# A change to a kernel

A Trainium2 kernel in raw Bass. Each change is traced through the code before it is run; then its result is given, and at the end why.

## The inputs

The reference program's inputs, by name, type and shape:

~~~text
x: float32 [32, 64, 1024]
itok_B_78_3631: int32 [32]
itok_B_0_23: int32 [32]
L0_cond_log_dt: float32 [64]
L0_cond_C: float32 [64, 64, 2]
L0_cond_log_A_real: float32 [64, 64]
L0_cond_A_imag: float32 [64, 64]
L0_cond_D: float32 [64]
L1_cond_W: float32 [1024, 1024]
L1_cond_b: float32 [1024]
L1_cond_lora_As: float32 [32, 1024, 16]
L1_cond_lora_Bs: float32 [32, 16, 1024]
~~~

## The kernel

This version passes the check below. Parts that the changes do not touch are left out, as marked.

~~~python
from contextlib import ExitStack
import concourse.bass as bass
from concourse import mybir
ALU = mybir.AluOpType
ACT = mybir.ActivationFunctionType
AX_X = mybir.AxisListType.X
F32 = mybir.dt.float32
F32R = mybir.dt.float32r
I32 = mybir.dt.int32
P = 128
B, H, L = 32, 64, 1024
N = 64
Q = 128
ND = L // Q
G = 8
NG = H // G
R = 16
SLOTS = 32
NT = B // 2
PI = 3.141592653589793
TWO_PI = 6.2831850
ROUND = 12582912.0
LOG2E = 1.4426950408889634
LN2_HI = 0.693359375
LN2_LO = -2.12194440e-4
NJ = Q + 1
MA, MB = 8, 16
C_J, C_EYE, C_REV, C_M2, C_OFF, C_OFFX, C_LPOS, C_EXP, C_BM, C_SEL, C_END = (
    0, 129, 257, 385, 449, 450, 451, 459, 483, 611, 613)
# ... lines 30 to 46 left out
def conv_then_lora(nc, xT, xB, par, dvec, lens, slots, wT, bias2, loraA, loraB, consts, out):
    kpad = nc.dram_tensor("kpad", [2, G, 2 * Q], F32, kind="Internal").ap()
    with ExitStack() as ctx:
        def sb(name, shape, dt=F32, stack=ctx):
            return stack.enter_context(nc.sbuf_tensor(name, shape, dt))
        def sem(name):
            return ctx.enter_context(nc.semaphore(name))
        x = sb("x", [P, H, ND * B])
        w_hi = sb("w_hi", [P, ND, L], F32R)
        before = ExitStack()
# ... lines 57 to 59 left out
        cst = sb("cst", [P, C_END])
        slot_ids = sb("slot_ids", [1, B], I32)
        credit = sb("credit", [1, 8])
        mask = sb("mask", [P, ND, B])
        one = ExitStack()
        modes = sb("modes", [P, H + G, MB + MA], stack=one)
        mag = sb("mag", [P, G, NJ], stack=one)
        turn = sb("turn", [P, G, NJ], stack=one)
        phase = sb("phase", [P, G, NJ], stack=one)
        exps = [sb(f"exps{u}", [P, G, Q], stack=one) for u in range(2)]
        exps_rev = sb("exps_rev", [P, G, NJ], stack=one)
        vin = sb("vin", [P, G, P], stack=one)
        rot = sb("rot", [P, G, 2, N], stack=one)
        hank = sb("hank", [P, G, Q], stack=one)
        toep = [sb(f"toep{u}", [P, G, Q], stack=one) for u in range(2)]
        st = [sb(f"st{u}", [P, G, ND - 1, B], stack=one) for u in range(2)]
        sa = sb("sa", [P, G, B], stack=one)
        sx = sb("sx", [P, G, B], stack=one)
        prm = exps[1][:].rearrange("p g j -> p (g j)")[:, 0:5 * H].rearrange("p (k h) -> p k h", k=5)
        freq = sb("freq", [P, H + G], stack=one)
        lam_own = sb("lam_own", [P, H], stack=one)
        lam_cross = sb("lam_cross", [P, H], stack=one)
# ... lines 82 to 86 left out
        zero = hank[0:2 * G, 0, :]
        one.close()
        two = ExitStack()
        a_raw = [sb(f"a_raw{u}", [P, 2, P], stack=two) for u in range(2)]
        b_raw = [sb(f"b_raw{u}", [2 * R, L], stack=two) for u in range(2)]
        xt = [sb(f"xt{u}", [P, ND, 2, H], stack=two) for u in range(2)]
        a_hi = [sb(f"a_hi{u}", [P, ND, 2 * R], F32R, stack=two) for u in range(2)]
        a_lo = [sb(f"a_lo{u}", [P, ND, 2 * R], F32R, stack=two) for u in range(2)]
        res = [sb(f"res{u}", [P, L], stack=two) for u in range(2)]
        h_f32 = sb("h_f32", [2 * R, P], stack=two)
        xs_hi = [sb(f"xs_hi{u}", [P, ND, P], F32R, stack=two) for u in range(2)]
        xs_lo = [sb(f"xs_lo{u}", [P, ND, P], F32R, stack=two) for u in range(2)]
        KB = 3 * 32 + 2
        b_stk = [sb(f"b_stk{u}", [KB, L], F32R, stack=two) for u in range(2)]
        h_stk = [sb(f"h_stk{u}", [KB, P], F32R, stack=two) for u in range(2)]
        bias = sb("bias", [KB, L], stack=two)
        bias_t = sb("bias_t", [KB, L], stack=two)
        zt = sb("zt", [P, ND, 2, H], stack=two)
        two.close()
        psU = ctx.enter_context(nc.psum_tensor("psU", [P, G, 256], F32))
        psY = ctx.enter_context(nc.psum_tensor("psY", [P, 2, 512], F32))
        psV = ctx.enter_context(nc.psum_tensor("psV", [P, 2, 512], F32))
# ... lines 109 to 116 left out
        flipped = sem("flipped")
# ... lines 118 to 120 left out
        act_param = sem("act_param")
        freq_ready = sem("freq_ready")
        lam_args = sem("lam_args")
        turn_ready = sem("turn_ready")
        whole_ready = sem("whole_ready")
        frac_ready = sem("frac_ready")
        sin_ready = sem("sin_ready")
# ... lines 128 to 130 left out
        rot_ready = sem("rot_ready")
# ... lines 132 to 135 left out
        u_ready = sem("u_ready")
        kcol_ready = sem("kcol_ready")
        k_turned = sem("k_turned")
        krow_ready = sem("krow_ready")
        scan_step = sem("scan_step")
        u_copied = sem("u_copied")
        pool_step = sem("pool_step")
        two_c = sem("two_c")
        y_ready = sem("y_ready")
        y_taken = sem("y_taken")
        mask_ready = sem("mask_ready")
        w_eye = sem("w_eye")
# ... lines 148 to 151 left out
        in_bias = sem("in_bias")
        in_xt = [sem(f"in_xt{u}") for u in range(2)]
        z_masked = sem("z_masked")
        x1_ready = sem("x1_ready")
        xs_hi_ready = sem("xs_hi_ready")
        xs_lo_ready = sem("xs_lo_ready")
        a_hi_ready = sem("a_hi_ready")
        a_lo_ready = sem("a_lo_ready")
# ... lines 160 to 164 left out
        out_taken = sem("out_taken")
        out_stored = [sem(f"out_stored{u}") for u in range(2)]
        STEPS = 5 * (ND - 2)
        YQ = G // 2
        def wait_layer1(eng):
            eng.wait_ge(y_taken, 2 + NG * YQ)
        def fraction(eng, q):
            eng.wait_ge(whole_ready, q + 1)
            eng.tensor_tensor(phase[:], turn[:], phase[:], ALU.subtract).then_inc(frac_ready, 1)
        def powers(eng, q, half):
            eng.wait_ge(sin_ready, q + 1)
            eng.wait_ge(mag_ready, q + 2)
            if not (isinstance(q, int) and q == 0):
                eng.wait_ge(v_made, q * 2 - 2 + half + 1)
                eng.wait_ge(fwd_ready, q * 2 - 2 + half + 1)
            rows = slice(4 * half, 4 * half + 4)
            eng.tensor_tensor(exps_rev[:, rows, :], phase[:, rows, :], mag[:, rows, :],
                              ALU.mult).then_inc(exps_ready, 1)
        block = ctx.enter_context(nc.Block())
        @block.sync
        def _(sp):
# ... lines 186 to 219 left out
            def load_xt(t, u):
                sp.dma_start(xt[u][:].rearrange("p d b h -> p (d b h)"), xB[bass.ds(t * P, P), :]).then_inc(in_xt[u], 16)
            def load_ab(t, u):
                for k in range(2):
                    s = sp.value_load(slot_ids[0:1, bass.ds(t * 2 + k, 1)], min_val=0, max_val=SLOTS - 1)
                    sp.dma_start(a_raw[u][:, k, :],
                                 loraA[bass.ds(s, 1)].rearrange("s p f -> (s p) f")).then_inc(in_a[u], 16)
                    sp.dma_start(b_raw[u][R * k:R * k + R, :],
                                 loraB[bass.ds(s, 1)].rearrange("s r f -> (s r) f")).then_inc(in_b[u], 16)
            sp.wait_ge(mag_ready, NG + 2)
            sp.wait_ge(sin_ready, NG + 1)
            for u in range(2):
                load_xt(u, u)
                load_ab(u, u)
            wait_layer1(sp)
            sp.dma_start(bias[3 * 32:KB, :], bias2).then_inc(in_bias, 16)
            def tile(t, u, last=False):
                if not last:
                    sp.wait_ge(a_lo_ready, t + 1)
                    sp.wait_ge(b_ready, t + 1)
                    load_ab(t + 2, u)
                    sp.wait_ge(xs_lo_ready, t + 1)
                    load_xt(t + 2, u)
                sp.wait_ge(out_taken, t * 2 + 4 + 2)
                sp.dma_start(out[bass.ds(t * P, P), :], res[u][:]).then_inc(out_stored[u], 16)
            with sp.Fori(0, NT // 2 - 1) as i:
                for u in range(2):
                    tile(i * 2 + u, u)
            for u in range(2):
                tile(NT - 2 + u, u, last=True)
            for u in range(2):
                sp.wait_ge(out_stored[u], 16 * (NT // 2 + 1))
        @block.tensor
        def _(pe):
            def make_v(q):
                pe.wait_ge(rot_ready, q + 1)
                for half in range(2):
                    pe.wait_ge(exps_ready, q * 2 + half + 1)
                    if not isinstance(q, int):
                        pe.wait_ge(toep_ready, q * 2 - 2 + half + 1)
                    elif q == 1:
                        pe.wait_ge(v_ready, half + 1)
                        if half == 0:
                            pe.wait_ge(krow_ready, 2)
                    for k in range(4):
                        c = 4 * half + k
                        mm = pe.matmul(psV[:, half, k * P:(k + 1) * P], exps_rev[:, c, 1:NJ],
                                       rot[:, c, :, :].rearrange("p a n -> p (a n)"), start=True, stop=True)
                    mm.then_inc(v_made, 1)
# ... lines 269 to 280 left out
            def turn_k(q):
                pe.wait_ge(kcol_ready, q + 1)
                if isinstance(q, int) and q == 1:
                    pe.wait_ge(toep_ready, 1)
                pe.matmul(psV[0:G, 0, 0:Q], kcol[:], cst[:, C_REV:C_REV + Q],
                          start=True, stop=True).then_inc(k_turned, 1)
# ... lines 287 to 294 left out
            def outputs(g, u):
                pe.wait_ge(toep_ready, g * 2 + 2)
                pe.wait_ge(fwd_ready, g * 2 + 2)
                for r in range(YQ):
                    pe.wait_ge(y_taken, g * YQ + r + 1)
                    for k in range(2):
                        c = 2 * r + k
                        pe.matmul(psY[:, r % 2, k * 256:(k + 1) * 256], toep[u][:, c, :],
                                  x[:, bass.ds(g * G + c, 1), :].rearrange("p a f -> p (a f)"),
                                  start=True, stop=False)
                        if c == 0:
                            pe.wait_ge(scan_step, g * STEPS + STEPS)
                        mm = pe.matmul(psY[:, r % 2, k * 256 + B:(k + 1) * 256], exps[u][:, c, :],
                                       st[u][:, c, :, :].rearrange("p d b -> p (d b)"), start=False, stop=True)
                    mm.then_inc(y_ready, 1)
            pe.wait_ge(in_small, 64)
            make_v(0)
            inject(0, 0, 0)
            turn_k(0)
            make_v(1)
# ... lines 315 to 328 left out
            def tile(t, u):
                acc = psU[:, 4 * u:4 * u + 4, :].rearrange("p a f -> p (a f)")
                hp = psY[0:2 * R, u, 0:P]
                pe.wait_ge(xs_lo_ready, t + 1)
                pe.wait_ge(a_lo_ready, t + 1)
                n = 0
                for c in range(ND):
                    for a, v in ((a_hi, xs_hi), (a_lo, xs_hi), (a_hi, xs_lo)):
                        mm = pe.matmul(hp, a[u][:, c, :], v[u][:, c, :],
                                       start=(n == 0), stop=(n == 3 * ND - 1))
                        n += 1
                mm.then_inc(h_ready, 1)
                pe.wait_ge(w_lo_ready, NG)
                pe.wait_ge(out_taken, t * 2 + 2)
                for half in range(2):
                    cols = slice(512 * half, 512 * half + 512)
                    for c in range(ND):
                        for v, w in ((xs_hi, w_hi), (xs_hi, w_lo), (xs_lo, w_hi)):
                            pe.matmul(acc[:, cols], v[u][:, c, :], w[:, c, cols],
                                      start=(c == 0 and w is w_hi and v is xs_hi), stop=False)
                    if half == 0:
                        pe.wait_ge(h_step, t * 4 + 4)
                        pe.wait_ge(b_ready, t + 1)
                    pe.matmul(acc[:, cols], h_stk[u][:, :], b_stk[u][:, cols],
                              start=False, stop=True).then_inc(out_ready, 1)
# ... lines 354 to 357 left out
        def _(act):
            def turns(q, part=range(G)):
                act.wait_ge(frac_ready, q)
                for c in part:
                    a = act.activation(turn[:, c, :], cst[:, C_J:C_J + NJ], ACT.Identity,
                                       bias=cst[:, C_OFF:C_OFF + 1], scale=freq[:, bass.ds(q * G + c, 1)])
                if c == G - 1:
                    a.then_inc(turn_ready, 1)
            def sines(q):
                act.wait_ge(frac_ready, q + 1)
                act.activation(phase[:], phase[:], ACT.Sin, scale=TWO_PI).then_inc(sin_ready, 1)
            def forward(q, u):
                for half in range(2):
                    act.wait_ge(exps_ready, q * 2 + half + 1)
                    if half == 0 and not isinstance(q, int):
                        act.wait_ge(y_ready, q * YQ - YQ)
                    rows = slice(4 * half, 4 * half + 4)
                    act.activation(exps[u][:, rows, :], exps_rev[:, rows, Q - 1::-1],
                                   ACT.Copy).then_inc(fwd_ready, 1)
            def copy_v(q):
                for half in range(2):
                    act.wait_ge(v_made, q * 2 + half + 1)
                    if not (isinstance(q, int) and q == 0):
                        act.wait_ge(u_ready, q * 2 - 2 + half + 1)
                        act.wait_ge(kcol_ready, q)
                    act.activation(vin[:, 4 * half:4 * half + 4, :].rearrange("p c s -> p (c s)"),
                                   psV[:, half, :], ACT.Copy).then_inc(v_ready, 1)
            def copy_u(q, u):
                for half in range(2):
                    act.wait_ge(u_ready, q * 2 + half + 1)
                    if half == 0 and not isinstance(q, int):
                        act.wait_ge(y_ready, q * YQ - YQ)
                    rows = slice(4 * half, 4 * half + 4)
                    act.activation(st[u][:, rows, :, :].rearrange("p c d b -> p c (d b)"),
                                   psU[:, rows, 0:(ND - 1) * B], ACT.Copy).then_inc(u_copied, 1)
            def k_rows(q):
                act.wait_ge(k_turned, q + 1)
                if not (isinstance(q, int) and q == 0):
                    act.wait_ge(k_stored, q * 16)
                act.activation(krow[:, 1:Q], psV[0:G, 0, 1:Q], ACT.Copy).then_inc(krow_ready, 1)
                act.activation(krow[:, 0:1], psV[0:G, 0, 0:1], ACT.Identity,
                               bias=d_sb[:, bass.ds(q, 1)]).then_inc(krow_ready, 1)
            def copy_toep(q, u, half):
                act.wait_ge(flipped, q * 2 + half + 1)
                if half == 0 and not (isinstance(q, int) and q < 2):
                    act.wait_ge(y_ready, q * YQ - YQ)
                act.activation(toep[u][:, 4 * half:4 * half + 4, :].rearrange("p c j -> p (c j)"),
                               psV[:, half, :], ACT.Copy).then_inc(toep_ready, 1)
            def split_w(g):
                act.wait_ge(w_eye, g + 1)
                act.activation(w_hi[:, bass.ds(g, 1), :], w_raw[:, bass.ds(g, 1), :],
                               ACT.Copy).then_inc(w_hi_ready, 1)
            def take_y(g, r):
                act.wait_ge(y_ready, g * YQ + r + 1)
                act.activation(x[:, bass.ds(g * G + 2 * r, 2), :],
                               psY[:, r % 2, :].rearrange("p (a f) -> p a f", a=2), ACT.Copy).then_inc(y_taken, 1)
# ... lines 414 to 424 left out
            forward(0, 0)
            sines(1)
            copy_v(0)
            turns(2)
            copy_u(0, 0)
            k_rows(0)
            forward(1, 1)
            copy_v(1)
            sines(2)
            copy_u(1, 1)
            for half in range(2):
                copy_toep(0, 0, half)
            with act.Fori(0, 3) as i:
                for u in range(2):
                    g = i * 2 + u
                    k_rows(g + 1)
                    turns(g + 3, range(0, G // 2))
                    take_y(g, 0)
                    turns(g + 3, range(G // 2, G))
                    take_y(g, 1)
                    take_y(g, 2)
                    split_w(g)
                    take_y(g, 3)
                    for half in range(2):
                        copy_toep(g + 1, 1 - u, half)
                    sines(g + 3)
                    copy_v(g + 2)
                    forward(g + 2, u)
                    copy_u(g + 2, u)
            k_rows(7)
# ... lines 455 to 457 left out
            for half in range(2):
                copy_toep(7, 1, half)
            split_w(7)
            for r in range(YQ):
                take_y(7, r)
            def split_x(t, u):
                act.wait_ge(out_ready, t * 2 + 2)
                act.wait_ge(x1_ready, t + 1)
                act.activation(xs_hi[u][:].rearrange("p d f -> p (d f)"),
                               xt[u][:].rearrange("p d b h -> p (d b h)"), ACT.Copy).then_inc(xs_hi_ready, 1)
            def split_a(t, u, i):
                act.wait_ge(in_a[u], i * 32 + 32)
                act.activation(a_hi[u][:].rearrange("p c (k r) -> p c k r", k=2),
                               a_raw[u][:].rearrange("p k (c r) -> p c k r", r=R), ACT.Copy).then_inc(a_hi_ready, 1)
            def take(t, u, i):
                for half in range(2):
                    act.wait_ge(out_ready, t * 2 + 4 + half + 1)
                    if half == 0:
                        act.wait_ge(out_stored[u], i * 16 + 16)
                    act.activation(res[u][:, 512 * half:512 * half + 512],
                                   psU[:, 4 * u + 2 * half:4 * u + 2 * half + 2, :].rearrange("p a f -> p (a f)"),
                                   ACT.Copy).then_inc(out_taken, 1)
            wait_layer1(act)
            split_x(0, 0)
            split_a(0, 0, 0)
            with act.Fori(0, NT // 2 - 1) as i:
                for u in range(2):
                    t = i * 2 + u
                    split_x(t + 1, 1 - u)
# ... lines 487 to 493 left out
        def _(dve):
            count = [0]
            def step(ins):
                mark(ins)
                dve.wait_ge(dve_step, count[0])
            def mark(ins):
                count[0] += 1
                ins.then_inc(dve_step, 1)
            tmp = st[1][:].rearrange("p g d b -> p (g d b)")
            def col(k, n=1):
                return tmp[:, k * H:(k + n) * H]
            def whole(q):
                dve.wait_ge(turn_ready, q + 1)
                if not (isinstance(q, int) and q == 0):
                    dve.wait_ge(exps_ready, q * 2)
                dve.tensor_scalar(phase[:], turn[:], ROUND, -ROUND, ALU.add, ALU.add).then_inc(whole_ready, 1)
            def sum_k(q):
                dve.wait_ge(v_ready, q * 2 + 2)
                if not (isinstance(q, int) and q == 0):
                    dve.wait_ge(k_turned, q)
                dve.tensor_reduce(kcol[:], vin[:, :, 0:N], AX_X, ALU.add).then_inc(kcol_ready, 1)
            def scan(q, u, fillers):
                base = q * STEPS
                fillers = list(fillers)
                def fill():
                    piece = fillers.pop(0) if fillers else None
                    if piece:
                        piece[0](*piece[1:])
                s = st[u]
                own = lam_own[:, bass.ds(q * G, G)].unsqueeze(2).to_broadcast([P, G, B])
                cross = lam_cross[:, bass.ds(q * G, G)].unsqueeze(2).to_broadcast([P, G, B])
                dve.wait_ge(u_copied, q * 2 + 2)
                if not (isinstance(q, int) and q == 0):
                    dve.wait_ge(scan_step, base)
                for d in range(1, ND - 1):
                    done = base + 5 * (d - 1)
                    if d > 1:
                        fill()
                        dve.wait_ge(scan_step, done)
                    dve.tensor_tensor(sa[:], s[:, :, d - 1, :], own, ALU.mult).then_inc(scan_step, 1)
                    dve.tensor_tensor(sx[0:N], s[N:P, :, d - 1, :], cross[N:P], ALU.mult).then_inc(scan_step, 1)
                    dve.tensor_tensor(sx[N:P], s[0:N, :, d - 1, :], cross[0:N], ALU.mult).then_inc(scan_step, 1)
                    dve.wait_ge(scan_step, done + 1)
                    dve.tensor_tensor(s[:, :, d, :], s[:, :, d, :], sa[:], ALU.add).then_inc(scan_step, 1)
                    fill()
                    dve.wait_ge(scan_step, done + 4)
                    dve.tensor_tensor(s[:, :, d, :], s[:, :, d, :], sx[:], ALU.add).then_inc(scan_step, 1)
                while fillers:
                    fill()
# ... lines 543 to 578 left out
            step(dve.tensor_scalar(wh, args[:, 0:3 * H], ROUND, -ROUND, ALU.add, ALU.add))
            step(dve.tensor_tensor(args[:, 0:3 * H], args[:, 0:3 * H], wh, ALU.subtract))
            dve.tensor_scalar(args[:, 3 * H:4 * H], args[:, 2 * H:3 * H], 0.5, None, ALU.mult).then_inc(lam_args, 1)
            whole(0)
            fraction(dve, 0)
            om, em1 = col(15), col(16)
            dve.wait_ge(act_param, 1)
            step(dve.tensor_scalar(om, tanh, -1.0, 1.0, ALU.mult, ALU.add))
            step(dve.reciprocal(om, om))
            step(dve.scalar_tensor_tensor(em1, tanh, 2.0, om, ALU.mult, ALU.mult))
            den, wr, wi = col(22), col(24), col(26)
            dve.wait_ge(two_c, 3)
            step(dve.reciprocal(den, den))
            mark(dve.scalar_tensor_tensor(wr, wr, 2.0, den, ALU.mult, ALU.mult))
# ... lines 593 to 601 left out
            mark(dve.tensor_tensor(m1, nr, wr, ALU.mult))
            mark(dve.tensor_tensor(m2, ni, wi, ALU.mult))
            mark(dve.tensor_tensor(m3, nr, wi, ALU.mult))
            mark(dve.tensor_tensor(m4, ni, wr, ALU.mult))
            mark(dve.tensor_tensor(lam_own[:], s_own, eq, ALU.mult))
            step(dve.tensor_tensor(lam_cross[:], s_cross, eq, ALU.mult))
            dve.tensor_tensor(coef[0:N, 0:H, 0], m1[0:N, :], m2[0:N, :], ALU.subtract).then_inc(coef_ready, 1)
            dve.tensor_tensor(coef[0:N, 0:H, 1], m3[0:N, :], m4[0:N, :], ALU.add).then_inc(coef_ready, 1)
            dve.tensor_tensor(coef[N:P, 0:H, 0], m3[N:P, :], m4[N:P, :], ALU.add).then_inc(coef_ready, 1)
            dve.tensor_tensor(coef[N:P, 0:H, 1], m2[N:P, :], m1[N:P, :], ALU.subtract).then_inc(coef_ready, 1)
            powers(dve, 0, 0)
            powers(dve, 0, 1)
            dve.tensor_tensor(mask[:], cst[:, C_LPOS:C_LPOS + ND].unsqueeze(2).to_broadcast([P, ND, B]),
                              len_sb[:].unsqueeze(1).to_broadcast([P, ND, B]), ALU.is_lt).then_inc(mask_ready, 1)
            whole(1)
            fraction(dve, 1)
            powers(dve, 1, 0)
            powers(dve, 1, 1)
            sum_k(0)
            scan(0, 0, [None, None, (whole, 2), None, (sum_k, 1)])
            with dve.Fori(0, 3) as i:
                for u in range(2):
                    g = i * 2 + u
                    scan(g + 1, 1 - u, [None] * 3 + [(whole, g + 3)])
                    sum_k(g + 2)
            scan(7, 1, [])
            wait_layer1(dve)
            def make_x1(t, u, i):
                z = x[:].rearrange("p h (d b) -> p d b h", b=B)[:, :, bass.ds(t * 2, 2), :]
                m = mask[:, :, bass.ds(t * 2, 2)].unsqueeze(3).to_broadcast([P, ND, 2, H])
                dve.tensor_tensor(zt[:], z, m, ALU.mult).then_inc(z_masked, 1)
                dve.wait_ge(in_xt[u], i * 16 + 16)
                dve.wait_ge(z_masked, t + 1)
                dve.tensor_tensor(xt[u][:].rearrange("p d b h -> p (d b h)"),
                                  xt[u][:].rearrange("p d b h -> p (d b h)"),
                                  zt[:].rearrange("p d b h -> p (d b h)"), ALU.add).then_inc(x1_ready, 1)
            def low_x(t, u):
                dve.wait_ge(xs_hi_ready, t + 1)
                dve.tensor_tensor(xs_lo[u][:].rearrange("p d f -> p (d f)"),
                                  xt[u][:].rearrange("p d b h -> p (d b h)"),
                                  xs_hi[u][:].rearrange("p d f -> p (d f)").bitcast(F32),
                                  ALU.subtract).then_inc(xs_lo_ready, 1)
            def low_a(t, u):
                dve.wait_ge(a_hi_ready, t + 1)
                dve.tensor_tensor(a_lo[u][:].rearrange("p c (k r) -> p c k r", k=2),
                                  a_raw[u][:].rearrange("p k (c r) -> p c k r", r=R),
                                  a_hi[u][:].bitcast(F32).rearrange("p c (k r) -> p c k r", k=2),
                                  ALU.subtract).then_inc(a_lo_ready, 1)
            def stack_b(t, u, i):
                dve.wait_ge(in_b[u], i * 32 + 32)
                dve.wait_ge(out_ready, t * 2 + 2)
                dve.tensor_copy(b_stk[u][0:32, :], b_raw[u][:]).then_inc(b_hi_ready, 1)
                dve.tensor_copy(b_stk[u][32:64, :], b_raw[u][:]).then_inc(b_hi_ready, 1)
                dve.wait_ge(b_hi_ready, t * 2 + 2)
                dve.tensor_tensor(b_stk[u][64:96, :], b_raw[u][:], b_stk[u][0:32, :].bitcast(F32),
                                  ALU.subtract).then_inc(b_ready, 1)
            def stack_h(t, u):
# ... lines 659 to 664 left out
                dve.wait_ge(h_step, t * 4 + 3)
                dve.tensor_tensor(h_stk[u][32:64, :], h_f32[:], h_stk[u][0:32, :].bitcast(F32),
                                  ALU.subtract).then_inc(h_step, 1)
            dve.wait_ge(mask_ready, 1)
            make_x1(0, 0, 0)
            low_x(0, 0)
            low_a(0, 0)
            make_x1(1, 1, 0)
            for u in range(2):
                mark(dve.memset(h_stk[u][3 * 32:KB, :].bitcast(F32), 1.0))
            dve.wait_ge(in_bias, 16)
            rows = slice(3 * 32, KB)
            hi = b_stk[0][rows, :]
            step(dve.tensor_copy(hi, bias[rows, :]))
            step(dve.tensor_tensor(bias_t[rows, :], bias[rows, :], hi.bitcast(F32), ALU.subtract))
            step(dve.tensor_scalar(bias[rows, :], hi.bitcast(F32), cst[rows, C_SEL:C_SEL + 1], None, ALU.mult))
            for u in range(2):
                step(dve.scalar_tensor_tensor(b_stk[u][rows, :], bias_t[rows, :], cst[rows, C_SEL + 1:C_SEL + 2],
                                              bias[rows, :], ALU.mult, ALU.add))
            stack_b(0, 0, 0)
            with dve.Fori(0, NT // 2 - 1) as i:
                for u in range(2):
                    t = i * 2 + u
                    stack_h(t, u)
# ... lines 689 to 698 left out
        def _(pool):
            def magnitude(q):
                if not (isinstance(q, int) and q == 0):
                    pool.wait_ge(exps_ready, q * 2)
                else:
                    pool.wait_ge(modes_ready, 1)
                t = modes[:, bass.ds(q * G, G), :]
                pool.tensor_tensor(mag[:, :, 0:Q].rearrange("p c (m n) -> p c m n", m=MA),
                                   t[:, :, MB:MB + MA].unsqueeze(3).to_broadcast([P, G, MA, MB]),
                                   t[:, :, 0:MB].unsqueeze(2).to_broadcast([P, G, MA, MB]),
                                   ALU.mult).then_inc(mag_ready, 1)
            def rotation(q):
                if not (isinstance(q, int) and q == 0):
                    pool.wait_ge(v_made, q * 2)
                else:
                    pool.wait_ge(coef_ready, 4)
                pool.tensor_tensor(rot[:].rearrange("p c a n -> p (c a) n"),
                                   cst[:, C_M2:C_M2 + N].unsqueeze(1).to_broadcast([P, 2 * G, N]),
                                   coef[:, bass.ds(q * G, G), :].rearrange("p c a -> p (c a)").unsqueeze(2)
                                   .to_broadcast([P, 2 * G, N]), ALU.mult).then_inc(rot_ready, 1)
            def eye_w(g):
                pool.wait_ge(in_w, g * 16 + 16)
                d = w_raw[:, bass.ds(g, 1), bass.ds(g * Q, Q)]
                pool.tensor_tensor(d, d, cst[:, C_EYE:C_EYE + P].unsqueeze(1), ALU.add).then_inc(w_eye, 1)
            def low_w(g):
                pool.wait_ge(w_hi_ready, g + 1)
                pool.tensor_tensor(w_lo[:, bass.ds(g, 1), :], w_raw[:, bass.ds(g, 1), :], w_hi[:, bass.ds(g, 1), :].bitcast(F32),
                                   ALU.subtract).then_inc(w_lo_ready, 1)
            pool.memset(credit[0:1, 0:1], 0.0).then_inc(y_taken, 2)
            pool.memset(credit[0:1, 1:2], 0.0).then_inc(out_ready, 4)
            pool.memset(credit[0:1, 2:3], 0.0).then_inc(out_taken, 4)
            pool.memset(credit[0:1, 3:4], 0.0).then_inc(out_stored[0], 16)
            pool.memset(credit[0:1, 4:5], 0.0).then_inc(out_stored[1], 16)
            tmp = st[1][:].rearrange("p g d b -> p (g d b)")
            pool.wait_ge(in_small, 64)
            pool.wait_ge(freq_ready, 2)
            for c in range(G):
                ins = pool.tensor_scalar(turn[:, c, :], cst[:, C_J:C_J + NJ], freq[:, c:c + 1],
                                         cst[:, C_OFF:C_OFF + 1], ALU.mult, ALU.add)
            ins.then_inc(turn_ready, 1)
            def col(k):
                return tmp[:, k * H:(k + 1) * H]
            are, aim, cr, ci = col(6), prm[:, 2, :], prm[:, 3, :], prm[:, 4, :]
# ... lines 742 to 745 left out
            pool.tensor_tensor(col(22), col(22), col(23), ALU.add).then_inc(two_c, 1)
            pool.tensor_tensor(col(24), col(24), col(25), ALU.add).then_inc(two_c, 1)
            pool.tensor_tensor(col(26), col(26), col(27), ALU.subtract).then_inc(two_c, 1)
            for q in range(2):
                magnitude(q)
                rotation(q)
            magnitude(2)
            fraction(pool, 2)
            rotation(2)
            with pool.Fori(0, 3) as i:
                for u in range(2):
                    g = i * 2 + u
                    eye_w(g)
                    powers(pool, g + 2, 0)
                    powers(pool, g + 2, 1)
                    magnitude(g + 3)
                    fraction(pool, g + 3)
                    low_w(g)
                    rotation(g + 3)
            for g in range(6, 8):
                eye_w(g)
                low_w(g)
def kernel(**inputs):
    import numpy as np
    import concourse.bacc as bacc
# ... lines 771 to 793 left out
    args = [nc.dram_tensor(n, v.shape, mybir.dt.from_np(v.dtype), kind="ExternalInput").ap()
            for n, v in arrays.items()]
    out = nc.dram_tensor("out", (B * H, L), F32, kind="ExternalOutput").ap()
# ... lines 797 to 800 left out
~~~

## The check

Each version is built for the chip and then run in the instruction-level simulator with its race detector on. The run must end, and the outputs must be finite and agree with the reference within bounds. A version can fail by a data race, a semaphore race, a deadlock, NaN or inf, wrong values, a read of memory that it has not written, or a refusal by the build. The simulator fills memory that was never written with NaN and refuses most reads of bytes that still belong to an earlier tile.

## Change 1, to the kernel above

~~~diff
--- before.py
+++ after.py
@@ -17,6 +17,7 @@
 R = 16
 SLOTS = 32
 NT = B // 2
+WARM = 20
 PI = 3.141592653589793
 TWO_PI = 6.2831850
 ROUND = 12582912.0
@@ -66,13 +67,15 @@
         mag = sb("mag", [P, G, NJ], stack=one)
         turn = sb("turn", [P, G, NJ], stack=one)
         phase = sb("phase", [P, G, NJ], stack=one)
-        exps = [sb(f"exps{u}", [P, G, Q], stack=one) for u in range(2)]
         exps_rev = sb("exps_rev", [P, G, NJ], stack=one)
         vin = sb("vin", [P, G, P], stack=one)
         rot = sb("rot", [P, G, 2, N], stack=one)
         hank = sb("hank", [P, G, Q], stack=one)
-        toep = [sb(f"toep{u}", [P, G, Q], stack=one) for u in range(2)]
-        st = [sb(f"st{u}", [P, G, ND - 1, B], stack=one) for u in range(2)]
+        exps, toep, st = [], [], []
+        for u in range(2):
+            exps.append(sb(f"exps{u}", [P, G, Q], stack=one))
+            toep.append(sb(f"toep{u}", [P, G, Q], stack=one))
+            st.append(sb(f"st{u}", [P, G, ND - 1, B], stack=one))
         sa = sb("sa", [P, G, B], stack=one)
         sx = sb("sx", [P, G, B], stack=one)
         prm = exps[1][:].rearrange("p g j -> p (g j)")[:, 0:5 * H].rearrange("p (k h) -> p k h", k=5)
@@ -87,21 +90,23 @@
         zero = hank[0:2 * G, 0, :]
         one.close()
         two = ExitStack()
+        KB = 3 * 32 + 2
         a_raw = [sb(f"a_raw{u}", [P, 2, P], stack=two) for u in range(2)]
         b_raw = [sb(f"b_raw{u}", [2 * R, L], stack=two) for u in range(2)]
         xt = [sb(f"xt{u}", [P, ND, 2, H], stack=two) for u in range(2)]
         a_hi = [sb(f"a_hi{u}", [P, ND, 2 * R], F32R, stack=two) for u in range(2)]
         a_lo = [sb(f"a_lo{u}", [P, ND, 2 * R], F32R, stack=two) for u in range(2)]
-        res = [sb(f"res{u}", [P, L], stack=two) for u in range(2)]
         h_f32 = sb("h_f32", [2 * R, P], stack=two)
-        xs_hi = [sb(f"xs_hi{u}", [P, ND, P], F32R, stack=two) for u in range(2)]
-        xs_lo = [sb(f"xs_lo{u}", [P, ND, P], F32R, stack=two) for u in range(2)]
-        KB = 3 * 32 + 2
-        b_stk = [sb(f"b_stk{u}", [KB, L], F32R, stack=two) for u in range(2)]
         h_stk = [sb(f"h_stk{u}", [KB, P], F32R, stack=two) for u in range(2)]
         bias = sb("bias", [KB, L], stack=two)
+        b_stk = [sb(f"b_stk{u}", [KB, L], F32R, stack=two) for u in range(2)]
         bias_t = sb("bias_t", [KB, L], stack=two)
         zt = sb("zt", [P, ND, 2, H], stack=two)
+        xs_hi, xs_lo = [], []
+        for u in range(2):
+            xs_hi.append(sb(f"xs_hi{u}", [P, ND, P], F32R, stack=two))
+            xs_lo.append(sb(f"xs_lo{u}", [P, ND, P], F32R, stack=two))
+        res = [sb(f"res{u}", [P, L], stack=two) for u in range(2)]
         two.close()
         psU = ctx.enter_context(nc.psum_tensor("psU", [P, G, 256], F32))
         psY = ctx.enter_context(nc.psum_tensor("psY", [P, 2, 512], F32))
@@ -121,6 +126,7 @@
         act_param = sem("act_param")
         freq_ready = sem("freq_ready")
         lam_args = sem("lam_args")
+        lam_ready = sem("lam_ready")
         turn_ready = sem("turn_ready")
         whole_ready = sem("whole_ready")
         frac_ready = sem("frac_ready")
@@ -138,6 +144,7 @@
         k_turned = sem("k_turned")
         krow_ready = sem("krow_ready")
         scan_step = sem("scan_step")
+        crossed = sem("crossed")
         u_copied = sem("u_copied")
         pool_step = sem("pool_step")
         two_c = sem("two_c")
@@ -153,6 +160,9 @@
         in_xt = [sem(f"in_xt{u}") for u in range(2)]
         z_masked = sem("z_masked")
         x1_ready = sem("x1_ready")
+        x1_first = sem("x1_first")
+        first_hi = sem("first_hi")
+        first_masked = sem("first_masked")
         xs_hi_ready = sem("xs_hi_ready")
         xs_lo_ready = sem("xs_lo_ready")
         a_hi_ready = sem("a_hi_ready")
@@ -165,7 +175,11 @@
         out_taken = sem("out_taken")
         out_stored = [sem(f"out_stored{u}") for u in range(2)]
         STEPS = 5 * (ND - 2)
+        HELPED = ND - 2
+        EARLY = H - G
         YQ = G // 2
+        def scan_base(q):
+            return 0 if isinstance(q, int) and q == 0 else q * STEPS - HELPED
         def wait_layer1(eng):
             eng.wait_ge(y_taken, 2 + NG * YQ)
         def fraction(eng, q):
@@ -231,7 +245,8 @@
             for u in range(2):
                 load_xt(u, u)
                 load_ab(u, u)
-            wait_layer1(sp)
+            sp.wait_ge(u_ready, 2 * NG)
+            sp.wait_ge(kcol_ready, NG)
             sp.dma_start(bias[3 * 32:KB, :], bias2).then_inc(in_bias, 16)
             def tile(t, u, last=False):
                 if not last:
@@ -240,15 +255,17 @@
                     load_ab(t + 2, u)
                     sp.wait_ge(xs_lo_ready, t + 1)
                     load_xt(t + 2, u)
-                sp.wait_ge(out_taken, t * 2 + 4 + 2)
-                sp.dma_start(out[bass.ds(t * P, P), :], res[u][:]).then_inc(out_stored[u], 16)
+                for half in range(2):
+                    sp.wait_ge(out_taken, t * 2 + 4 + half + 1)
+                    cols = slice(512 * half, 512 * half + 512)
+                    sp.dma_start(out[bass.ds(t * P, P), cols], res[u][:, cols]).then_inc(out_stored[u], 16)
             with sp.Fori(0, NT // 2 - 1) as i:
                 for u in range(2):
                     tile(i * 2 + u, u)
             for u in range(2):
                 tile(NT - 2 + u, u, last=True)
             for u in range(2):
-                sp.wait_ge(out_stored[u], 16 * (NT // 2 + 1))
+                sp.wait_ge(out_stored[u], 32 * (NT // 2 + 1))
         @block.tensor
         def _(pe):
             def make_v(q):
@@ -303,11 +320,15 @@
                                   x[:, bass.ds(g * G + c, 1), :].rearrange("p a f -> p (a f)"),
                                   start=True, stop=False)
                         if c == 0:
-                            pe.wait_ge(scan_step, g * STEPS + STEPS)
+                            pe.wait_ge(scan_step, scan_base(g) + STEPS - (HELPED if isinstance(g, int) and g == NG - 1 else 0)
+                                       if not (isinstance(g, int) and g == 0) else STEPS - HELPED)
                         mm = pe.matmul(psY[:, r % 2, k * 256 + B:(k + 1) * 256], exps[u][:, c, :],
                                        st[u][:, c, :, :].rearrange("p d b -> p (d b)"), start=False, stop=True)
                     mm.then_inc(y_ready, 1)
             pe.wait_ge(in_small, 64)
+            pe.wait_ge(lam_args, 1)
+            for _ in range(WARM):
+                pe.matmul(psV[:, 0, 0:256], cst[:, C_EYE:C_EYE + P], cst[:, 0:256], start=True, stop=True)
             make_v(0)
             inject(0, 0, 0)
             turn_k(0)
@@ -425,12 +446,11 @@
             forward(0, 0)
             sines(1)
             copy_v(0)
-            turns(2)
             copy_u(0, 0)
             k_rows(0)
+            sines(2)
             forward(1, 1)
             copy_v(1)
-            sines(2)
             copy_u(1, 1)
             for half in range(2):
                 copy_toep(0, 0, half)
@@ -438,17 +458,19 @@
                 for u in range(2):
                     g = i * 2 + u
                     k_rows(g + 1)
-                    turns(g + 3, range(0, G // 2))
+                    split_w(g)
+                    turns(g + 3, range(0, 1))
                     take_y(g, 0)
-                    turns(g + 3, range(G // 2, G))
+                    turns(g + 3, range(1, 4))
                     take_y(g, 1)
+                    turns(g + 3, range(4, 7))
                     take_y(g, 2)
-                    split_w(g)
+                    turns(g + 3, range(7, 8))
                     take_y(g, 3)
                     for half in range(2):
                         copy_toep(g + 1, 1 - u, half)
+                    copy_v(g + 2)
                     sines(g + 3)
-                    copy_v(g + 2)
                     forward(g + 2, u)
                     copy_u(g + 2, u)
             k_rows(7)
@@ -458,11 +480,10 @@
             for half in range(2):
                 copy_toep(7, 1, half)
             split_w(7)
-            for r in range(YQ):
-                take_y(7, r)
+            take_y(7, 0)
             def split_x(t, u):
                 act.wait_ge(out_ready, t * 2 + 2)
-                act.wait_ge(x1_ready, t + 1)
+                act.wait_ge(x1_ready, t)
                 act.activation(xs_hi[u][:].rearrange("p d f -> p (d f)"),
                                xt[u][:].rearrange("p d b h -> p (d b h)"), ACT.Copy).then_inc(xs_hi_ready, 1)
             def split_a(t, u, i):
@@ -473,13 +494,20 @@
                 for half in range(2):
                     act.wait_ge(out_ready, t * 2 + 4 + half + 1)
                     if half == 0:
-                        act.wait_ge(out_stored[u], i * 16 + 16)
+                        act.wait_ge(out_stored[u], i * 32 + 32)
                     act.activation(res[u][:, 512 * half:512 * half + 512],
                                    psU[:, 4 * u + 2 * half:4 * u + 2 * half + 2, :].rearrange("p a f -> p (a f)"),
                                    ACT.Copy).then_inc(out_taken, 1)
-            wait_layer1(act)
-            split_x(0, 0)
+            def split_first(rows, count):
+                act.wait_ge(x1_first, count)
+                act.activation(xs_hi[0][:].rearrange("p d (b h) -> p d b h", b=2)[:, :, :, rows],
+                               xt[0][:, :, :, rows], ACT.Copy).then_inc(first_hi, 1)
             split_a(0, 0, 0)
+            take_y(7, 1)
+            split_first(slice(0, EARLY), 1)
+            take_y(7, 2)
+            take_y(7, 3)
+            split_first(slice(EARLY, H), 2)
             with act.Fori(0, NT // 2 - 1) as i:
                 for u in range(2):
                     t = i * 2 + u
@@ -512,8 +540,9 @@
                 if not (isinstance(q, int) and q == 0):
                     dve.wait_ge(k_turned, q)
                 dve.tensor_reduce(kcol[:], vin[:, :, 0:N], AX_X, ALU.add).then_inc(kcol_ready, 1)
-            def scan(q, u, fillers):
-                base = q * STEPS
+            def scan(q, u, fillers, helped=False):
+                base = scan_base(q)
+                size = 4 if helped else 5
                 fillers = list(fillers)
                 def fill():
                     piece = fillers.pop(0) if fillers else None
@@ -526,17 +555,20 @@
                 if not (isinstance(q, int) and q == 0):
                     dve.wait_ge(scan_step, base)
                 for d in range(1, ND - 1):
-                    done = base + 5 * (d - 1)
+                    done = base + size * (d - 1)
                     if d > 1:
                         fill()
                         dve.wait_ge(scan_step, done)
                     dve.tensor_tensor(sa[:], s[:, :, d - 1, :], own, ALU.mult).then_inc(scan_step, 1)
                     dve.tensor_tensor(sx[0:N], s[N:P, :, d - 1, :], cross[N:P], ALU.mult).then_inc(scan_step, 1)
-                    dve.tensor_tensor(sx[N:P], s[0:N, :, d - 1, :], cross[0:N], ALU.mult).then_inc(scan_step, 1)
+                    if not helped:
+                        dve.tensor_tensor(sx[N:P], s[0:N, :, d - 1, :], cross[0:N], ALU.mult).then_inc(scan_step, 1)
                     dve.wait_ge(scan_step, done + 1)
                     dve.tensor_tensor(s[:, :, d, :], s[:, :, d, :], sa[:], ALU.add).then_inc(scan_step, 1)
                     fill()
-                    dve.wait_ge(scan_step, done + 4)
+                    dve.wait_ge(scan_step, done + size - 1)
+                    if helped:
+                        dve.wait_ge(crossed, (HELPED if q else 0) + d)
                     dve.tensor_tensor(s[:, :, d, :], s[:, :, d, :], sx[:], ALU.add).then_inc(scan_step, 1)
                 while fillers:
                     fill()
@@ -579,13 +611,13 @@
             step(dve.tensor_scalar(wh, args[:, 0:3 * H], ROUND, -ROUND, ALU.add, ALU.add))
             step(dve.tensor_tensor(args[:, 0:3 * H], args[:, 0:3 * H], wh, ALU.subtract))
             dve.tensor_scalar(args[:, 3 * H:4 * H], args[:, 2 * H:3 * H], 0.5, None, ALU.mult).then_inc(lam_args, 1)
-            whole(0)
-            fraction(dve, 0)
             om, em1 = col(15), col(16)
             dve.wait_ge(act_param, 1)
             step(dve.tensor_scalar(om, tanh, -1.0, 1.0, ALU.mult, ALU.add))
             step(dve.reciprocal(om, om))
             step(dve.scalar_tensor_tensor(em1, tanh, 2.0, om, ALU.mult, ALU.mult))
+            whole(0)
+            fraction(dve, 0)
             den, wr, wi = col(22), col(24), col(26)
             dve.wait_ge(two_c, 3)
             step(dve.reciprocal(den, den))
@@ -602,15 +634,15 @@
             mark(dve.tensor_tensor(m1, nr, wr, ALU.mult))
             mark(dve.tensor_tensor(m2, ni, wi, ALU.mult))
             mark(dve.tensor_tensor(m3, nr, wi, ALU.mult))
-            mark(dve.tensor_tensor(m4, ni, wr, ALU.mult))
-            mark(dve.tensor_tensor(lam_own[:], s_own, eq, ALU.mult))
-            step(dve.tensor_tensor(lam_cross[:], s_cross, eq, ALU.mult))
+            step(dve.tensor_tensor(m4, ni, wr, ALU.mult))
             dve.tensor_tensor(coef[0:N, 0:H, 0], m1[0:N, :], m2[0:N, :], ALU.subtract).then_inc(coef_ready, 1)
             dve.tensor_tensor(coef[0:N, 0:H, 1], m3[0:N, :], m4[0:N, :], ALU.add).then_inc(coef_ready, 1)
             dve.tensor_tensor(coef[N:P, 0:H, 0], m3[N:P, :], m4[N:P, :], ALU.add).then_inc(coef_ready, 1)
             dve.tensor_tensor(coef[N:P, 0:H, 1], m2[N:P, :], m1[N:P, :], ALU.subtract).then_inc(coef_ready, 1)
             powers(dve, 0, 0)
             powers(dve, 0, 1)
+            dve.tensor_tensor(lam_own[:], s_own, eq, ALU.mult).then_inc(lam_ready, 1)
+            dve.tensor_tensor(lam_cross[:], s_cross, eq, ALU.mult).then_inc(lam_ready, 1)
             dve.tensor_tensor(mask[:], cst[:, C_LPOS:C_LPOS + ND].unsqueeze(2).to_broadcast([P, ND, B]),
                               len_sb[:].unsqueeze(1).to_broadcast([P, ND, B]), ALU.is_lt).then_inc(mask_ready, 1)
             whole(1)
@@ -618,20 +650,39 @@
             powers(dve, 1, 0)
             powers(dve, 1, 1)
             sum_k(0)
-            scan(0, 0, [None, None, (whole, 2), None, (sum_k, 1)])
+            whole(2)
+            fraction(dve, 2)
+            dve.wait_ge(lam_ready, 2)
+            scan(0, 0, [None, None, None, None, None, (sum_k, 1)], helped=True)
             with dve.Fori(0, 3) as i:
                 for u in range(2):
                     g = i * 2 + u
-                    scan(g + 1, 1 - u, [None] * 3 + [(whole, g + 3)])
+                    scan(g + 1, 1 - u, [None] * 5 + [(whole, g + 3)])
                     sum_k(g + 2)
-            scan(7, 1, [])
-            wait_layer1(dve)
+            scan(7, 1, [], helped=True)
+            def x1_early(rows, n, taken):
+                dve.wait_ge(y_taken, taken)
+                z = x[:].rearrange("p h (d b) -> p d b h", b=B)[:, :, 0:2, rows]
+                m = mask[:, :, 0:2].unsqueeze(3).to_broadcast([P, ND, 2, rows.stop - rows.start])
+                dve.tensor_tensor(zt[:, :, :, rows], z, m, ALU.mult).then_inc(first_masked, 1)
+                dve.wait_ge(in_xt[0], 16)
+                dve.wait_ge(first_masked, n)
+                dve.tensor_tensor(xt[0][:, :, :, rows], xt[0][:, :, :, rows], zt[:, :, :, rows],
+                                  ALU.add).then_inc(x1_first, 1)
+            def low_early(rows, n, last=False):
+                dve.wait_ge(first_hi, n)
+                ins = dve.tensor_tensor(xs_lo[0][:].rearrange("p d (b h) -> p d b h", b=2)[:, :, :, rows],
+                                        xt[0][:, :, :, rows],
+                                        xs_hi[0][:].bitcast(F32).rearrange("p d (b h) -> p d b h", b=2)[:, :, :, rows],
+                                        ALU.subtract)
+                if last:
+                    ins.then_inc(xs_lo_ready, 1)
             def make_x1(t, u, i):
                 z = x[:].rearrange("p h (d b) -> p d b h", b=B)[:, :, bass.ds(t * 2, 2), :]
                 m = mask[:, :, bass.ds(t * 2, 2)].unsqueeze(3).to_broadcast([P, ND, 2, H])
                 dve.tensor_tensor(zt[:], z, m, ALU.mult).then_inc(z_masked, 1)
                 dve.wait_ge(in_xt[u], i * 16 + 16)
-                dve.wait_ge(z_masked, t + 1)
+                dve.wait_ge(z_masked, t)
                 dve.tensor_tensor(xt[u][:].rearrange("p d b h -> p (d b h)"),
                                   xt[u][:].rearrange("p d b h -> p (d b h)"),
                                   zt[:].rearrange("p d b h -> p (d b h)"), ALU.add).then_inc(x1_ready, 1)
@@ -665,23 +716,25 @@
                 dve.wait_ge(h_step, t * 4 + 3)
                 dve.tensor_tensor(h_stk[u][32:64, :], h_f32[:], h_stk[u][0:32, :].bitcast(F32),
                                   ALU.subtract).then_inc(h_step, 1)
-            dve.wait_ge(mask_ready, 1)
-            make_x1(0, 0, 0)
-            low_x(0, 0)
-            low_a(0, 0)
-            make_x1(1, 1, 0)
+            x1_early(slice(0, EARLY), 1, 2 + (NG - 1) * YQ)
             for u in range(2):
                 mark(dve.memset(h_stk[u][3 * 32:KB, :].bitcast(F32), 1.0))
             dve.wait_ge(in_bias, 16)
             rows = slice(3 * 32, KB)
             hi = b_stk[0][rows, :]
+            dve.wait_ge(flipped, 2 * NG)
             step(dve.tensor_copy(hi, bias[rows, :]))
             step(dve.tensor_tensor(bias_t[rows, :], bias[rows, :], hi.bitcast(F32), ALU.subtract))
             step(dve.tensor_scalar(bias[rows, :], hi.bitcast(F32), cst[rows, C_SEL:C_SEL + 1], None, ALU.mult))
             for u in range(2):
                 step(dve.scalar_tensor_tensor(b_stk[u][rows, :], bias_t[rows, :], cst[rows, C_SEL + 1:C_SEL + 2],
                                               bias[rows, :], ALU.mult, ALU.add))
+            low_early(slice(0, EARLY), 1)
+            low_a(0, 0)
+            x1_early(slice(EARLY, H), 2, 2 + NG * YQ)
             stack_b(0, 0, 0)
+            low_early(slice(EARLY, H), 2, last=True)
+            make_x1(1, 1, 0)
             with dve.Fori(0, NT // 2 - 1) as i:
                 for u in range(2):
                     t = i * 2 + u
@@ -727,15 +780,25 @@
             pool.memset(credit[0:1, 0:1], 0.0).then_inc(y_taken, 2)
             pool.memset(credit[0:1, 1:2], 0.0).then_inc(out_ready, 4)
             pool.memset(credit[0:1, 2:3], 0.0).then_inc(out_taken, 4)
-            pool.memset(credit[0:1, 3:4], 0.0).then_inc(out_stored[0], 16)
-            pool.memset(credit[0:1, 4:5], 0.0).then_inc(out_stored[1], 16)
+            pool.memset(credit[0:1, 3:4], 0.0).then_inc(out_stored[0], 32)
+            pool.memset(credit[0:1, 4:5], 0.0).then_inc(out_stored[1], 32)
             tmp = st[1][:].rearrange("p g d b -> p (g d b)")
+            def first_turns(q):
+                for c in range(G):
+                    ins = pool.tensor_scalar(turn[:, c, :], cst[:, C_J:C_J + NJ], freq[:, q * G + c:q * G + c + 1],
+                                             cst[:, C_OFF:C_OFF + 1], ALU.mult, ALU.add)
+                ins.then_inc(turn_ready, 1)
+            def help_scan(q, u):
+                pool.wait_ge(lam_ready, 2)
+                pool.wait_ge(u_copied, q * 2 + 2)
+                cross = lam_cross[0:N, q * G:q * G + G].unsqueeze(2).to_broadcast([N, G, B])
+                for d in range(1, ND - 1):
+                    if scan_base(q) + 4 * (d - 1) > 0:
+                        pool.wait_ge(scan_step, scan_base(q) + 4 * (d - 1))
+                    pool.tensor_tensor(sx[N:P], st[u][0:N, :, d - 1, :], cross, ALU.mult).then_inc(crossed, 1)
             pool.wait_ge(in_small, 64)
             pool.wait_ge(freq_ready, 2)
-            for c in range(G):
-                ins = pool.tensor_scalar(turn[:, c, :], cst[:, C_J:C_J + NJ], freq[:, c:c + 1],
-                                         cst[:, C_OFF:C_OFF + 1], ALU.mult, ALU.add)
-            ins.then_inc(turn_ready, 1)
+            first_turns(0)
             def col(k):
                 return tmp[:, k * H:(k + 1) * H]
             are, aim, cr, ci = col(6), prm[:, 2, :], prm[:, 3, :], prm[:, 4, :]
@@ -746,11 +809,16 @@
             pool.tensor_tensor(col(22), col(22), col(23), ALU.add).then_inc(two_c, 1)
             pool.tensor_tensor(col(24), col(24), col(25), ALU.add).then_inc(two_c, 1)
             pool.tensor_tensor(col(26), col(26), col(27), ALU.subtract).then_inc(two_c, 1)
-            for q in range(2):
-                magnitude(q)
-                rotation(q)
+            magnitude(0)
+            rotation(0)
+            magnitude(1)
+            pool.wait_ge(frac_ready, 2)
+            first_turns(2)
+            rotation(1)
+            pool.wait_ge(rot_ready, 2)
+            help_scan(0, 0)
+            pool.wait_ge(crossed, HELPED)
             magnitude(2)
-            fraction(pool, 2)
             rotation(2)
             with pool.Fori(0, 3) as i:
                 for u in range(2):
@@ -759,12 +827,16 @@
                     powers(pool, g + 2, 0)
                     powers(pool, g + 2, 1)
                     magnitude(g + 3)
+                    low_w(g)
                     fraction(pool, g + 3)
-                    low_w(g)
                     rotation(g + 3)
-            for g in range(6, 8):
-                eye_w(g)
-                low_w(g)
+            eye_w(6)
+            eye_w(7)
+            pool.wait_ge(w_eye, NG)
+            help_scan(7, 1)
+            pool.wait_ge(crossed, 2 * HELPED)
+            low_w(6)
+            low_w(7)
 def kernel(**inputs):
     import numpy as np
     import concourse.bacc as bacc
~~~

### Trace

1. The diff, hunk by hunk.
   - `WARM = 20` is a new constant.
   - Stack `one` now interleaves `exps`, `toep` and `st` per `u`. Stack `two` is reordered, with `bias` before `b_stk`, and with `xs_hi`/`xs_lo` and then `res` last.
   - New semaphores: `lam_ready`, `crossed`, `x1_first`, `first_hi`, `first_masked`.
   - `HELPED = 6`, `EARLY = 56` and `scan_base` are added.
   - SP: the wait before the bias load changes, and the output is stored in halves with `out_stored` in units of 32.
   - PE: the `scan_step` threshold of `outputs` changes, and warm-up matmuls into psV are added.
   - ACT: `turns(2)` is removed; `sines`, `split_w`, `turns` and `copy_v` are reordered. `split_x` waits `x1_ready, t`. `split_first` replaces `split_x(0, 0)`.
   - DVE: `scan` gains `helped`, `lam_*` moves, and `x1_early`/`low_early` replace `make_x1(0, 0, 0)` and `low_x(0, 0)`. The `z_masked` wait becomes `t`.
   - Pool: `first_turns(2)` and `help_scan` are added, and low_w moves ahead of fraction.

2. Scan counts. STEPS = 30. The helped scan 0 makes 4·6 = 24 increments, and `scan_base(1)` = 30−6 = 24. For g = 3, base is 84 and the end 114, which `scan_base(g) + STEPS` gives. For g = 7, base is 204, the scan adds 24, and PE waits 204+30−6 = 228. Inside a helped step, `done + size - 1` = done+3 covers sa, sx[0:N] and the first add. `crossed` is awaited at d, or at 6+d for scan 7. All agree.

3. Does `help_scan` overwrite `sx[N:P]` too early? For d = 2 of scan 0 Pool waits `scan_step` 4, which is the last add of d = 1, the reader of sx. For scan 7, d = 1, it waits 204, the end of scan 6. The operands are SBUF only, and both inputs start at partition 0; the output starts at 64. The Trainium skill does not say that a Pool output must start where its inputs do. `lam_ready` 2 orders `lam_cross` before its Pool read.

4. Startup order. `first_turns(2)` waits `frac_ready` 2, and fraction 1 was the last reader of `turn`. The count goes 1, 2, 3, and `whole(2)` waits 3. ACT now meets `sines(2)` before `forward(1, 1)`. It needs DVE's fraction 2, which needs powers 1 (v_made 2, fwd_ready 2, sin_ready 2) and sum_k 0 (v_ready 2). `forward(0)`, `sines(1)` and `copy_v(0)` all precede it on ACT. No cycle there.

5. ACT loop, g = 0. `split_w(0)` needs `eye_w(0)`, the first Pool work of the trip. `turns(3)` increments only in the part that holds c = 7. `sines(3)` needs fraction 3, behind `low_w(0)`, whose `w_hi_ready` comes from the earlier `split_w(0)`. For g = 5 the same chain reaches fraction 8. These waits are met.

6. Overlay bytes, from the common start of stacks one and two. modes 0–6912, mag to 11040, turn to 15168, phase to 19296, exps_rev to 23424, vin to 27520, rot to 31616, hank to 35712. exps0 to 39808, toep0 to 43904, st0 to 51072, exps1 to 55168. In stack two: bias 24064–28160, b_stk0 to 32256, b_stk1 to 36352, bias_t to 40448, zt to 44544, xs_hi0 to 48640, xs_lo0 to 52736.

7. Does `low_early` overwrite exps1 while `outputs(7)` reads it? xs_lo0 covers exps1 bytes 0–1664, which is c = 0 to 3. `first_hi` 1 follows `take_y(7, 1)`, which waits `y_ready` 30, after c = 3. zt and xs_hi0 cover toep0 and st0, whose last reader `outputs(6)` is over at `y_taken` 30. Both are ordered.

8. Does the bias load meet rot? Its bytes 27520–28160 on partitions 96 and 97 are rot's. The last writer is Pool's `rotation(8)` at g = 5. The bias load waits `u_ready` 16, `kcol_ready` 8, `mag_ready` 10 and `sin_ready` 9. `fraction(8)`, behind `sin_ready` 9, precedes `rotation(8)` on Pool. The old `wait_layer1` covered it through `w_eye` and `split_w(7)`; ACT's `copy_u(7)` needs `u_ready` 16 before any later `split_w`. No printed wait orders the pair. SP lines 186 to 219 are left out, so this is a possible data race. The following DVE writes are covered by `crossed` 12.

9. Removed `mask_ready` wait. The mask write is followed on DVE by `whole(1)`, and `fraction` waits for that. The Trainium skill states that the VectorE queue is strict FIFO, so the mask is complete. The first `low_early` carries no increment for the same reason: the last one carries `xs_lo_ready`.

10. Output counts. `out_stored` starts at 32 and gains 32 per tile. `take` waits 32i+32, and the end waits 32·9 = 288 = 32+8·32. The Trainium skill warns that an intermediate DMA count says nothing about which bytes landed, but these waits are at the full sum. Closed.

11. Counts that lost tile 0. `make_x1(0)` is gone, so `z_masked` and `x1_ready` reach t after tile t, and both waits were lowered to t. `xs_lo_ready` keeps its tile-0 increment through `low_early(..., last=True)`. What of `xs_hi_ready`? It was incremented once per `split_x`, and `split_x(0, 0)` is removed. Its replacement ends `ACT.Copy).then_inc(first_hi, 1)`.

12. The waiter is `low_x`: `dve.wait_ge(xs_hi_ready, t + 1)`, which no hunk touches. After the change, `split_x(1)` raises the count to 1, while `low_x(1, 1)` needs 2. A mid tile t = 8 finds 8 after its own split and needs 9. For t = 15 the total is 15, one each from tiles 1 to 15, and 16 is needed. Could an extra increment exist in the left-out lines? Those lines are unchanged, and NT = 16 gives no tile 16 to split. `low_x(15, 1)` can therefore never start.

13. How early does it stop? `low_x(1)` could continue only after `split_x(2)`, which needs `x1_ready` 2 from `make_x1(2)`. The DVE order of those calls is left out, but the last tile hangs in any order. Without `xs_lo_ready` 16, PE's `pe.wait_ge(xs_lo_ready, t + 1)` for tile 15 stays unmet, `out_ready` stops short, ACT's `take` waits, and SP waits on `out_taken`.

14. Weighing. The rot/bias overlap of step 8 is a possible race that rests on left-out SP lines and on timing. The lost `xs_hi_ready` increment is a shortfall on every schedule, since count 16 is required and 15 are made. The forecast is a hang in layer two, with DVE waiting in `low_x`.

Verdict before the run: it deadlocks (chance of passing: 4 in 100).

### Result

The version failed with a data race.

~~~text
RaceCondition: Single-core race (core 0)
WRITE(bias) without proper synchronization with prior op WRITE(rot) which is Pool instruction #89, but this WRITE is only synchronized with Pool instructions through #88. The current op is SDMA packets on HWDGE queue of SP (qSPDynamicHW) engines 0,1 (#47 on engine 0).
Prior Instruction I-2515 :  PL TensorTensor out=[dt.float32@rot_set:[[1024, 128], [1, 1024]]] in=[dt.float32@cst_set+385:[[613, 128], [0, 16], [1, 64]], dt.float32@coef_set:R[Pool_tmp_2520][[144, 128], [1, 16], [0, 64]]] op=AluOpType.mult  update:S[rot_ready]++1
Current Instruction I-224 :  SP DMACopy wait:S[kcol_ready]>=8 out=[dt.float32@bias_set+98304:[[1024, 2], [1, 1024]]] in=[dt.float32@bias2_set:[[1024, 2], [1, 1024]]] queue=qSPDynamicHW mode=Copy oob_is_err=True cce_op=AluOpType.bypass single_packet=False ant_dge_precooked=True  update:S[in_bias]+=16
~~~

## Trying a fix

Step 8 found it: SP's `bias` write, waiting only for `kcol_ready` 8, races Pool's #89, `rotation(8)`; Pool is covered through #88. SP must wait for `rot_ready` 9. Steps 11 and 12 found the lost `xs_hi_ready` count; `low_x` must wait for t.

~~~diff
--- before.py
+++ after.py
@@ -248,4 +248,5 @@
             sp.wait_ge(u_ready, 2 * NG)
             sp.wait_ge(kcol_ready, NG)
+            sp.wait_ge(rot_ready, NG + 1)
             sp.dma_start(bias[3 * 32:KB, :], bias2).then_inc(in_bias, 16)
             def tile(t, u, last=False):
@@ -688,5 +689,5 @@
                                   zt[:].rearrange("p d b h -> p (d b h)"), ALU.add).then_inc(x1_ready, 1)
             def low_x(t, u):
-                dve.wait_ge(xs_hi_ready, t + 1)
+                dve.wait_ge(xs_hi_ready, t)
                 dve.tensor_tensor(xs_lo[u][:].rearrange("p d f -> p (d f)"),
                                   xt[u][:].rearrange("p d b h -> p (d b h)"),
~~~

Pool calls `rotation` for 0 to 8, so `rot_ready` reaches 9 without needing the bias load, and the new wait closes no cycle. `split_x` runs for tiles 1 to 15, so the lowered wait counts the right tile, and tile 0 goes through `first_hi`. The remaining risk is another overlay in the reordered stack two, or a left-out line that still counts tile 0. A pass is likely. Chance of passing: 77 in 100.

The patched version passed the check.

The run passed with both hunks. Neither was tested alone, and the patched version was not run on a chip. The patch cures the race and keeps the new layout, but SP's bias load gives up its overlap with `rotation(8)`. "waiting only for `kcol_ready` 8" is false: `sp.wait_ge(u_ready, 2 * NG)` and earlier waits precede the load too. That `split_x` reaches tile 15 rests on left-out lines, so it is likely.

## Why change 1 failed

The rule, from the message: a DMA's write to shared bytes must be synchronized with another engine's prior write to them. In the first kernel, `bias` lay over `st0` and `st1`, behind `wait_layer1(sp)`. The second rule: where an increment is removed, the thresholds that count it must drop, unless another increment replaces it.

A chip could be harmed: the Trainium skill says engines synchronize only through semaphores, so a late `rotation(8)` could overwrite 160 bias columns. That is not run.

The trace in hindsight. Step 8 found the exact pair and bytes. Step 14 went wrong: it made the race rest "on timing" and ranked a hang above it. The left-out SP lines were a fair doubt, which the message settles: Pool is covered only through #88. The check runs a race detector, which judges ordering, and the printed waits ahead of the bias load reach no further than `fraction(8)`. The load also comes at the end of layer one, before `low_x` could starve.

The order that step 8 credits to the old `wait_layer1` existed, but the old layout had `bias` over `st0` and `st1`, so that overlap is new.

Steps 11 and 12 found a second fault, a lost increment of `xs_hi_ready`. The patched version lowers the wait in `low_x` to t and ends. That the failing version would have hung there is likely, but not run: the race stopped it first, and no run had the `rot_ready` wait alone.

To carry over. When a change moves overlaid buffers or weakens the wait before a write into one, recompute the overlaps and require waits that order the write after the last accesses to the shared bytes. An unordered pair met early outranks a later hang where a race detector runs.
